# A change to a kernel

A Trainium2 kernel in raw Bass. Each change is traced through the code before it is run; then its result is given, and at the end why.

## The inputs

From the reference program:

~~~python
kernel_name = 'mk_recurrent_d2_jaxref_r8_2ba5a2'
~~~

The reference program's inputs, by name, type and shape:

~~~text
L0_attn_x: float32 [2, 1024, 128]
L0_attn_Wq: float32 [128, 128]
L0_attn_bq: float32 [128]
L0_attn_Wk: float32 [128, 128]
L0_attn_bk: float32 [128]
L0_attn_Wv: float32 [128, 128]
L0_attn_bv: float32 [128]
L0_attn_Wp: float32 [128, 128]
L0_attn_bp: float32 [128]
L0_attn_bias_table: float32 [249, 16]
L0_attn_temperature: float32 [1]
L0_ffn_router_w: float32 [8, 128]
L0_ffn_expert_bias: float32 [8]
L0_ffn_w1: float32 [8, 256, 128]
L0_ffn_w3: float32 [8, 256, 128]
L0_ffn_w2: float32 [8, 128, 256]
L0_ffn_sw1: float32 [2, 256, 128]
L0_ffn_sw3: float32 [2, 256, 128]
L0_ffn_sw2: float32 [2, 128, 256]
L1_attn_W_Q: float32 [128, 128]
L1_attn_W_K: float32 [128, 128]
L1_attn_W_V: float32 [128, 128]
L1_attn_W_O: float32 [128, 128]
L1_ffn_ln1_w: float32 [128]
L1_ffn_ln1_b: float32 [128]
L1_ffn_ln2_w: float32 [128]
L1_ffn_ln2_b: float32 [128]
L1_ffn_smha_sim: float32 [128, 8]
L1_ffn_smha_gates: float32 [8]
L1_ffn_q_proj: float32 [8, 128, 128]
L1_ffn_k_proj: float32 [8, 128, 128]
L1_ffn_v_proj: float32 [8, 128, 128]
L1_ffn_o_proj: float32 [8, 128, 128]
L1_ffn_moe_sim: float32 [128, 8]
L1_ffn_moe_gates: float32 [8]
L1_ffn_w1: float32 [8, 128, 128]
L1_ffn_w2: float32 [8, 128, 128]
~~~

## The kernel

This version passes the check below. Parts that the changes do not touch are left out, as marked.

~~~python
import math
from contextlib import ExitStack
import concourse.bass as bass
from concourse import mybir
F32 = mybir.dt.float32
BF16 = mybir.dt.bfloat16
F32R = mybir.dt.float32r
ALU = mybir.AluOpType
ACT = mybir.ActivationFunctionType
AX = mybir.AxisListType
P = 128
C = 128
# ... lines 13 to 15 left out
NC = TOK // 512
HEADS, HD = 16, 8
HG = 4
NG = HEADS // HG
GROUPS = BATCH * NG
KT = SEQ // P
PARTS = 3
PAIRS = HG // 2
HALVES = 2 * GROUPS
ROWS = 6 * HD
TROWS = ROWS + PARTS
Q_ROWS = ((0, 0, 3), (1, 3, 2), (2, 5, 1))
K_ROWS = ((0, 3), (3, 2), (5, 1))
RINGS, LEAD_RING = (3, 4), 2
ST_BANKS = (4, 3)
EXP = 8
FFN_SEQ = EXP + 2
UNITS = 2 * FFN_SEQ * NC
FFN_LAG = 3
LEAD_FROM, LEAD_REST = 10, 8
LEAD_SCORES = 2 * (UNITS - LEAD_FROM) + LEAD_REST
SCORES_A_HALF = 26
REL = 249
DREV = 384
NEG = -1.0e30
LN_EPS = 1e-5
class Chain:
    def __init__(self, eng, sem):
        self.eng, self.sem, self.n, self.term = eng, sem, 0, 0
    def link(self, ins):
        self.n += 1
        ins.then_inc(self.sem, 1)
        self.eng.wait_ge(self.sem, self.term + self.n)
    def enter(self, it, per):
        self.start, self.per, self.term = self.n, per, it * per
    def leave(self, iters):
        assert self.n - self.start == self.per, (self.n - self.start, self.per)
        self.n, self.term = self.start + self.per * iters, 0
def t_steps(layer, H):
    h = H % 2
    if layer == 0:
        return [(kt, 0) for kt in range(KT)]
    return [(kt, max(0, kt - 4 * h) * P) for kt in range(4 * h + 4)]
def s_units(layer, H):
    h = H % 2
    out = []
    for q in ((2, 3, 0, 1) if h == 0 else (4, 5, 6, 7)):
        width = SEQ if layer == 0 else (q + 1) * P
# ... lines 64 to 70 stand in the diff
    for what in first:
        if what[0] in ("S", "M") and n == 2:
            parts.append([])
            n = 0
        n += what[0] == "S"
        parts[-1].append(what)
    return parts
LAG = (1, 2)
COMBINE_AFTER, MAX_AFTER = 1, (8, 5)
GATE_HALF, COMB_HALF = 4, 7
TAIL = [(HALVES - 2, i) for i in range(4)] + [(HALVES - 1, i) for i in range(8)]
AHEAD = 16
def stands_before(layer, H, stream, ends):
    if layer == 0:
        upto = min(LEAD_SCORES + SCORES_A_HALF * H, KT * HG * 2 * HALVES // 2)
        return [n for n, what in enumerate(stream) if what[0] == "S"][upto - 1] + 1
    return ends[0] + 14 if H == 0 else ends[min(H + 1, HALVES - 1)] + 8
def s_stream(layer):
    stream, late, ends = [], [], []
    for H in range(HALVES):
        for n, what in enumerate(s_units(layer, H)):
            stream.append(what)
            late = [(name, K, k - 1) for name, K, k in late]
            stream += [(name, K) for name, K, k in late if k == 0]
            late = [x for x in late if x[2] > 0]
        ends.append(len(stream))
# ... lines 97 to 105 stand in the diff
    return what[5] + 60 if what[0] == "S" else 200
def s_plan(layer):
    stream, ends = s_stream(layer)
    marks = [min(stands_before(layer, H, stream, ends), len(stream)) if H + 1 < HALVES else len(stream) for H in range(HALVES)]
    plan = []
    for H in range(HALVES):
        part = stream[marks[H]:marks[H + 1] if H + 1 < HALVES else len(stream)]
        steps = t_steps(layer, H)
# ... lines 114 to 120 stand in the diff
            done += cost(what)
        if layer == 1 and H == COMB_HALF:
            here[2].append(("C",))
        plan.append(here)
    return stream[:marks[0]], plan
def ring_of(layer):
    first, plan = s_plan(layer)
    place, n = {}, 0
    for what in first + [w for H in plan for step in H for w in step]:
        if what[0] != "K":
            place[what] = n
            n += 1
    return place, n
def ring_banks(layer, first, count):
    lead = sum(what[0] != "K" for what in first) if layer == 0 else 0
    banks = [U % (LEAD_RING if U < lead else RINGS[layer]) for U in range(count)]
    before = [max((V for V in range(U) if banks[V] == banks[U]), default=None) for U in range(count)]
    return banks, before
TILES = BATCH * KT
VALUES_AT = 6
MULTIPLY = {}
for _n, (_first, _per) in enumerate(((7, 2), (11, 4), (15, 2), (19, 4))):
    for _e in range(EXP):
        MULTIPLY.setdefault(_first + _e // _per, []).append((_n, _e))
SUMS_AT = {12: 0, 14: 1, 20: 2, 22: 3}
STEPS = 23
CHAIN_0 = {"hs": 14, "stats": 15, "sqrt": 15, "norm": 16, "z": 17, "split": 19, "rows": 18, "logits": 19, "gate": 20, "comb": 21}
CHAIN_1 = {"hs": 22, "stats": 23, "sqrt": 23, "norm": 23, "z": 26, "split": 29, "rows": 28, "logits": 30, "gate": 31, "comb": 33}
def turn_places():
    order = []
    def chain(b, plan, n):
        if n == plan["hs"]:
            order.extend([("hs", 2 * b), ("hs", 2 * b + 1)])
        if n == plan["z"]:
            order.extend([("z", 2 * b), ("z", 2 * b + 1)])
        for name in ("rows", "logits", "comb"):
            if n == plan[name]:
                order.append((name, b))
    for i in range(STEPS + 2 * EXP):
        if 2 <= i < TILES + 2:
            order.extend([("P", i - 2, part) for part in range(1 + ((i - 2) % KT >= 4))])
        chain(0, CHAIN_0, i)
        chain(1, CHAIN_1, i)
    return {what: n for n, what in enumerate(order)}
TURN = turn_places()
def block_net(nc, a, out):
    ctx = ExitStack()
    with ctx:
# ... lines 169 to 176 left out
        sum_dram = [dram(f"sum_dram{l}", (HALVES, HG, 512), F32) for l in range(2)]
        drev_dram = dram("drev_dram", (NG, HG, 2, PARTS, DREV), BF16)
        comb_dram = [dram(f"comb_dram{n}", (P, P), F32) for n in range(3)]
        PS = ctx.enter_context(nc.psum_tensor("PS", [P, 8 * 512], F32))
        def bank(n, lo=0, hi=512):
            return PS[:, n * 512 + lo:n * 512 + hi]
# ... lines 183 to 239 left out
        Qs = [[bf(k, 4).rearrange("p (r t) -> p r t", r=PAIRS) for k in q_at[l]] for l in range(2)]
        Ks = [[bf(k, 4).rearrange("p (r t) -> p r t", r=PAIRS) for k in k_at[l]] for l in range(2)]
        ones_rows = bf(62, 2)[0:32 * PARTS, :]
        V = at(64, 8).rearrange("p (g k c) -> p g k c", g=GROUPS, k=KT)
# ... lines 244 to 248 left out
        Hst = [bf(k, 6).rearrange("p (r x c) -> p r x c", r=PAIRS, x=2 * PARTS) for k in (132, 138, 40, 16)]
# ... lines 250 to 339 left out
        att = [{n: sem(f"{n}{l}") for n in (
            "ld0", "ld1", "ld2", "ld3", "m_ld",
            "ring_full", "ring_free", "st_ps", "e_done", "av_done", "o_ev", "mx_ready", "mp_ready", "v_staged",
# ... lines 343 to 356 left out
        first_units, unit_plan, place, n_units, ring_bank, ring_before = [], [], [], [], [], []
        for l in range(2):
            first_part, planned = s_plan(l)
            first_units.append(first_part)
            unit_plan.append(planned)
            where, count = ring_of(l)
            place.append(where)
            n_units.append(count)
            banks, before = ring_banks(l, first_part, count)
            ring_bank.append(banks)
            ring_before.append(before)
        lead = lead_parts(first_units[0])
        assert len(lead) == UNITS + LEAD_REST // 2 and all(len(part) > 0 for part in lead[LEAD_FROM:])
        def row_bank(c):
            return (2, 1, 2, 3)[c]
        def st_bank(l, m, lo=0, hi=512):
            return bank(7 - ST_BANKS[l] + m % ST_BANKS[l], lo, hi)
# ... lines 374 to 383 left out
        def last_s(l, H):
            return max(place[l][w] for w in s_units(l, H)) + 1
# ... lines 386 to 389 left out
        def turn_bank(what, lo=0, hi=512):
# ... lines 391 to 410 left out
        def load_group(eng, l, G, pieces=range(4)):
            for piece in pieces:
                hh = piece // 2
                dr, rows, at_ = ((q_dram[l], ROWS, q_at[l]), (k_dram[l], TROWS, k_at[l]))[piece % 2]
                src = bass.AP(tensor=dr.tensor, offset=(G * HG + hh) * rows * SEQ,
                              ap=[[SEQ, rows], [2 * rows * SEQ, PAIRS], [1, SEQ]])
                dst = bf(at_[G], 4)[64 * hh:64 * hh + rows, :].rearrange("p (r t) -> p r t", r=PAIRS)
                eng.dma_start(dst, src).then_inc(att[l][f"ld{G // 2}"], 16)
# ... lines 419 to 438 left out
        def _(sp):
# ... lines 440 to 443 left out
            first += [(cols[:, k:k + 1], a[name].rearrange("(p a) -> p a", a=1)) for k, name in enumerate(("L0_attn_bq", "L0_attn_bk"))]
            first += [(temp, a["L0_attn_temperature"].partition_broadcast(P)), (bvb[:, :], a["L0_attn_bv"].partition_broadcast(P)),
                      (erow[:, 0, :], a["L0_ffn_expert_bias"].partition_broadcast(P))]
            assert len(first) == FIRST_LOADS
# ... lines 448 to 462 left out
            late += [(cols[:, k:k + 1], a[name].rearrange("(p a) -> p a", a=1)) for k, name in enumerate((
                "L0_attn_bp", "L1_ffn_ln1_w", "L1_ffn_ln1_b", "L1_ffn_ln2_w", "L1_ffn_ln2_b"), 2)]
            late += [(dst[:, 1, :], a[name]) for dst, name in ((wq, "L1_WQT"), (wk, "L1_WKT"), (wv, "L1_WVT"))]
            for l, name in enumerate(("L0_attn_Wp", "L1_WOT")):
                w_v = a[name].rearrange("(g j d) c -> j d g c", g=NG, j=HG)
                late += [(wo[32 * j:32 * j + HD, l, :, :], w_v[j]) for j in range(HG)]
            assert len(late) == LATE_LOADS
# ... lines 470 to 477 left out
            def max_rows(l, H):
                A, G, h = att[l], H // 2, H % 2
                sp.wait_ge(A["ring_free"], place[l]["M", H] + 1)
                if H:
                    sp.wait_ge(A["m_ld"], 64 * H)
                for j in range(HG):
                    row, first = 64 * (j % 2) + ROWS, 12 * (PAIRS * (j % 2) + j // 2)
# ... lines 485 to 499 left out
            def attention_feed(l, then):
# ... lines 501 to 505 left out
                for H in range(HALVES):
# ... lines 507 to 510 left out
                    if H + LAG[l] < HALVES:
                        max_rows(l, H + LAG[l])
                    then.get(H, nothing)()
                sums_out(l, HALVES - 1)
                sums_back(l, HALVES - 1)
# ... lines 516 to 533 left out
            def first_feed():
                A = att[0]
                for n, part in enumerate(lead):
                    if n < UNITS:
# ... lines 538 to 547 left out
                sp.wait_ge(h3_ps, UNITS)
                load_bias(3)
                for H in range(HALVES):
# ... lines 551 to 593 left out
            assert rw_at[6:] == (24, 40)
# ... lines 595 to 597 left out
            def comb_out():
                sp.wait_ge(att[1]["ring_free"], place[1]["C",] + 1)
                sp.dma_start(comb_dram[1], combT[:, :]).then_inc(comb_stored, 16)
                sp.wait_ge(comb_stored, 32)
            def rw_behind(H, *experts):
                sp.wait_ge(att[1]["st_ps"], HG * steps_before(1, H + 1))
# ... lines 604 to 607 left out
            sp.wait_ge(att[1]["st_ps"], HG * steps_before(1, HALVES))
# ... lines 609 to 612 left out
            sp.wait_ge(att[1]["r_done"], HALVES)
# ... lines 614 to 630 left out
        def _(pool):
# ... lines 632 to 661 left out
            def attention(l):
# ... lines 663 to 689 left out
                if l == 0:
                    for n, part in enumerate(lead):
# ... lines 692 to 694 left out
                        if n < UNITS:
                            gate_unit(n)
                    rest_of_sums()
                    for H in range(HALVES):
# ... lines 699 to 711 left out
                for H in range(HALVES):
                    if H % 2 == 0 and H // 2 + 1 < GROUPS:
                        stage(H // 2 + 1)
                    if H + LAG[l] < HALVES:
# ... lines 716 to 720 left out
                normalise(HALVES - 1)
# ... lines 722 to 767 left out
        def _(act):
# ... lines 769 to 773 left out
            def split_hi(l, b):
                part = slice(b * SEQ, (b + 1) * SEQ)
                pairs = ((q32b[b], qspb[b]), (k32b[b], kspb[b])) if l else (
                    (q32[:, part], qsp[:, :, part]), (k32[:, part], ksp[:, :, part]))
                for n, (src, dst) in enumerate(pairs):
                    act.wait_ge(q_ev if n == 0 else k_ev, 4 * l + 2 * b + 2)
                    s.activation(dst[:, 0, :], src, ACT.Copy).then_inc(hi_done, 1)
                for n, (src, dst) in enumerate(pairs):
# ... lines 782 to 790 left out
            def attention(l, loads):
# ... lines 792 to 800 left out
                if l == 0:
                    for k in range(2, UNITS):
                        gate_half(k)
                    act.wait_ge(y_done, UNITS)
                    for c in range(NC):
                        s.activation(n1T[:, chunk(c)], bank(4 + c), ACT.Silu).then_inc(y_ev, 1)
                for H in range(HALVES):
                    if H in loads:
                        loads[H]()
                    for i, (kt, off) in enumerate(t_steps(l, H)):
                        n = steps_before(l, H) + i
                        if l == 0 and H == HALVES - 1 and i == 6:
# ... lines 813 to 815 left out
                        for j in range(HG):
                            act.wait_ge(A["st_ps"], m + 1)
                            w = 512 - off
                            s.activation(Pr[:, m % 8, 0:w], st_bank(l, m, 0, w), ACT.Exp).then_inc(A["e_done"], 1)
# ... lines 820 to 826 left out
                evac(HALVES - 1)
# ... lines 828 to 873 left out
            def next_group(l, G, pieces=range(4)):
                if G % 2 and pieces[0] == 0:
                    act.wait_ge(att[l][f"ld{G // 2}"], 64)
# ... lines 877 to 910 left out
            def last_rows():
                act.wait_ge(comb_stored, 32)
                act.wait_ge(att[1]["st_ps"], HG * steps_before(1, HALVES - 2))
# ... lines 914 to 919 left out
            attention(1, {
# ... lines 921 to 924 left out
                HALVES - 2: last_rows})
# ... lines 926 to 1007 left out
            for b in range(BATCH):
                for u in range(2 * EXP):
                    U = 16 * b + u
                    if b == 0:
                        chain(1, CHAIN_1, STEPS + u)
                    act.wait_ge(i_ps, U + 1)
                    if U < 4:
                        act.wait_ge(ox_made, 4 * EXP)
                    else:
                        act.wait_ge(i_g, U - 3)
                    s.activation(ga[:, U % 4, :], bank(U % 4), ACT.Gelu).then_inc(i_gelu, 1)
# ... lines 1019 to 1025 left out
        def _(dve):
# ... lines 1027 to 1071 left out
            def split_rest(l, b):
                part = slice(b * SEQ, (b + 1) * SEQ)
                pairs = ((q32b[b], qspb[b]), (k32b[b], kspb[b])) if l else (
                    (q32[:, part], qsp[:, :, part]), (k32[:, part], ksp[:, :, part]))
                for n, (src, dst) in enumerate(pairs):
                    dve.wait_ge(hi_done, 4 * l + 2 * b + n + 1)
                    v.tensor_tensor(src, src, dst[:, 0, :], ALU.subtract).then_inc(rest_done, 1)
                for n, (src, dst) in enumerate(pairs):
# ... lines 1080 to 1094 left out
            def gate_first(n):
                lg, top2, act_mask, _, _ = gate_bufs(n)
                top(n, top2, lg)
                own.link(v.scalar_tensor_tensor(act_mask[:, :, :], top2[:, :, :], NEG, lg[:, :, :], ALU.mult, ALU.add))
            def gate_second(n):
                _, _, act_mask, gated, _ = gate_bufs(n)
# ... lines 1101 to 1105 left out
            def gate_shift(n):
                lg, top2, act_mask, gated, _ = gate_bufs(n)
# ... lines 1108 to 1118 left out
            def gate_weights(n):
                _, top2, _, gated, comb = gate_bufs(n)
# ... lines 1121 to 1214 left out
                    second_comb(b)
            def unit(x, end):
                if x < end:
                    if x == 0:
                        dve.wait_ge(att[1]["av_done"], steps_before(1, HALVES - 2))
                    if x >= 2:
                        dve.wait_ge(elo_made, x - 1)
                    unit_rows(dve, x)
                    tok = chunk(x // EXP)
                    v.tensor_tensor(Xe[x % 2], n1T[:, tok], rwb[x % EXP][:, tok], ALU.mult).then_inc(x_made, 1)
                if x >= 1 and x != EXP or x == end:
                    hi, lo = unit_x(x - 1)
                    dve.wait_ge(ehi_made, x)
                    v.tensor_tensor(lo, Xe[(x - 1) % 2], hi, ALU.subtract).then_inc(elo_made, 1)
            def attention(l):
                A = att[l]
                def sequence(units):
                    for what in units:
                        if what[0] == "K":
                            H = what[1]
                            par = H % 2
                            if two_halves(l, H):
                                dve.wait_ge(A["ring_free"], last_s(l, H))
                                v.tensor_tensor(mneg[:, par, :], mx[:, par, 0, :], mx[:, par, 1, :], ALU.min).then_inc(A["mx_ready"], 1)
                            continue
                        U = place[l][what]
                        dve.wait_ge(A["ring_full"], U + 1)
                        if what[0] == "S":
                            _, H, j, q, kh, w = what
                            n = 8 * (j % 2) + 4 * (j // 2) + q % 4
                            v.reduce_max(mx[:, H % 2, kh, n:n + 1], bank(ring_bank[l][U], 0, w), axis=AX.X, negate=True).then_inc(A["ring_free"], 1)
                        elif what[0] == "M":
                            H = what[1]
                            if H >= 2:
                                dve.wait_ge(A["m_ld"], 64 * (H - 1))
                            v.tensor_copy(mrow[:, H % 2, :], bank(ring_bank[l][U], 0, P)[0:48, :]).then_inc(A["ring_free"], 1)
                        else:
                            v.tensor_copy(combT[:, :], bank(ring_bank[l][U], 0, P)).then_inc(A["ring_free"], 1)
                def invert(H):
                    par = H % 2
                    dve.wait_ge(A["sum_in"], 16 * (H + 1))
                    if H >= 2:
                        dve.wait_ge(A["sum_out"], 16 * (H - 1))
# ... lines 1258 to 1266 stand in the diff
                    sequence(first_units[l][AHEAD:])
                for H in range(HALVES):
                    for i in range(len(t_steps(l, H))):
                        if l == 1 and H == GATE_HALF and i == 0:
                            gate_logits(1)
                        if l == 1 and H == GATE_HALF + 1 and i == 0:
                            gate_first(1)
                        if l == 1 and H == GATE_HALF + 1 and i == 3:
                            gate_second(1)
                        if l == 1 and H == GATE_HALF + 1 and i == 6:
                            gate_shift(1)
                        if l == 1 and H == GATE_HALF + 3 and i == 0:
                            gate_weights(1)
                        sequence(unit_plan[l][H][i])
                        if l == 1 and (H, i) in TAIL[:EXP + 1]:
                            unit(TAIL.index((H, i)), EXP)
                        if H >= 1 and i == sum_step(l, H):
                            invert(H - 1)
                return invert
            def x_ready(c):
                dve.wait_ge(x_in[c], 16)
            layer_norm(1, xtok, ztok, x_ready)
            dve.wait_ge(w_in, 16 * FIRST_LOADS)
            own.link(v.tensor_scalar(qscale, temp, 0.1, 10.0, ALU.max, ALU.min))
            own.link(v.tensor_scalar(qscale, qscale, math.sqrt(C), None, ALU.mult))
            own.link(v.reciprocal(qscale, qscale))
            dve.wait_ge(router_in, 32)
            own.link(v.memset(dfull[:, :], 0.0))
            own.link(v.tensor_scalar(dfull[:, DREV - 1 - REL:DREV - 1], tblr[:, :], tblr[:, 0:1], qscale[0:HEADS, :],
                                     ALU.subtract, ALU.mult))
            own.link(v.tensor_copy(dpart[:, 0, :], dfull[:, :]))
            own.link(v.tensor_tensor(dfull[:, :], dfull[:, :], dpart[:, 0, :], ALU.subtract))
            own.link(v.tensor_copy(dpart[:, 1, :], dfull[:, :]))
            v.tensor_tensor(dpart[:, 2, :], dfull[:, :], dpart[:, 1, :], ALU.subtract).then_inc(setup_done, 1)
            def values(l, first):
                for c in range(NC):
                    dve.wait_ge(v_ps, 4 * l + c + 1)
                    b, k0 = c // 2, 4 * (c % 2)
                    dst = V[:, b * NG:(b + 1) * NG, k0:k0 + 4, :].rearrange("p g k c -> p k g c")
                    src = bank(first + c).rearrange("p (k g c) -> p k g c", k=4, g=NG)
                    if l == 0:
                        bias = bvb[:, :].rearrange("p (g c) -> p g c", g=NG).unsqueeze(1).to_broadcast([P, 4, NG, 32])
                        v.tensor_tensor(dst, src, bias, ALU.add).then_inc(v_ev, 1)
# ... lines 1310 to 1385 left out
            dve.wait_ge(att[1]["av_done"], steps_before(1, HALVES))
# ... lines 1387 to 1389 left out
            for x in range(EXP, NC * EXP + 1):
                unit(x, NC * EXP)
                if x == EXP + 1:
                    invert_sums(HALVES - 1)
# ... lines 1394 to 1427 left out
            for b in range(BATCH):
                for u in range(2 * EXP):
                    U, e, c = 16 * b + u, u // 2, u % 2
                    if b == 0:
                        chain(1, CHAIN_1, STEPS + u)
                    dve.wait_ge(i_gelu, U + 1)
                    if U >= 4:
                        dve.wait_ge(i_used, U - 3)
                    dve.wait_ge(rw_in[e], (48 if e >= 6 else 32) + 16 * b)
                    v.tensor_tensor(gg[:, U % 4, :], ga[:, U % 4, :], rwb[e][:, chunk(2 * b + c)], ALU.mult).then_inc(i_g, 1)
# ... lines 1438 to 1446 left out
        def _(pe):
# ... lines 1448 to 1459 left out
            def project_qk(l, q_first, k_first, ready):
                for b in range(BATCH):
                    for w, first, done in ((wq, q_first, q_ps), (wk, k_first, k_ps)):
                        for c in (2 * b, 2 * b + 1):
                            ready(c)
                            mm(bank(first + c), w[:, l, :], xnT[:, 512 * c:512 * (c + 1)]).then_inc(done, 1)
# ... lines 1466 to 1493 left out
            def attention(l):
# ... lines 1495 to 1497 left out
                def s_adds(what, dst):
                    _, H, j, q, kh, w = what
                    G, pr, row = H // 2, j // 2, 64 * (j % 2)
                    if l == 0 and q < 2 and kh == 1:
                        h0 = 256 if q == 0 else 384
                        pieces = []
                        for part in range(PARTS):
                            for half in range(2):
                                rows = slice(64 - 64 * half, P - 64 * half) if (part, half) != (PARTS - 1, 1) else slice(0, P)
                                pieces.append((dst[rows, h0:512], flip_of(row, half)[:, rows], Hst[G % NG][row:row + 64, pr, PARTS * half + part, 0:512 - h0]))
                        return pieces
                    if l == 1 and q // 4 == kh:
                        return [(dst[:, w - P:w], m_[row:row + 64, :], o_[row:row + 64, :])
                                for m_, o_ in zip(*((mask_kq, mask_kq_sw), (identb, identb_sw)) if row == 0 else
                                                  ((mask_kq_sw, mask_kq), (identb_sw, identb)))]
                    return []
                def s_main(what, dst, alone):
                    _, H, j, q, kh, w = what
                    G, pr, row = H // 2, j // 2, 64 * (j % 2)
                    return mm(dst, Qs[l][G][row:row + ROWS, pr, q * P:(q + 1) * P], Ks[l][G][row:row + ROWS, pr, 512 * kh:512 * kh + w], stop=alone)
                def add_in_turn(adds, done):
                    for n in range(len(adds[0])):
                        for dst, weights, moving in (adds[0][n], adds[1][n]):
                            ins = mm(dst, weights, moving, start=False, stop=n == len(adds[0]) - 1)
                            if n == len(adds[0]) - 1:
                                ins.then_inc(done, 1)
                def wait_ring(U):
                    if ring_before[l][U] is not None:
                        pe.wait_ge(A["ring_free"], ring_before[l][U] + 1)
                def ring_unit(what):
                    if what[0] == "K":
                        return
                    U = place[l][what]
                    if what[0] == "S":
                        _, H, j, q, kh, w = what
                        if what == s_units(l, H)[0] and H % 4 == 0:
                            pe.wait_ge(A[f"ld{H // 4}"], 64)
                        if what == s_units(l, H)[0] and H % 4 == 2:
                            pe.wait_ge(A[f"ld{H // 4}"], 128)
                        if l == 0 and H % 2 == 0 and q < 2:
                            pe.wait_ge(h_ld[H // 2 % NG], 64)
                    elif what[0] == "M":
                        pe.wait_ge(A["mp_ready"], what[1] + 1)
                    else:
                        pe.wait_ge(comb_ready, 2)
                    if what[0] == "S":
                        dst = bank(ring_bank[l][U], 0, what[5])
                        adds = s_adds(what, dst)
                        if l == 1 or not adds:
                            wait_ring(U)
                            ins = s_main(what, dst, not adds)
                            for n, (dst, weights, moving) in enumerate(adds):
# ... lines 1550 to 1556 stand in the diff
                            s_main(what, dst, False)
                            wait_ring(U + 1)
                            s_main(other, dst2, False)
                            add_in_turn((adds, s_adds(other, dst2)), A["ring_full"])
                        return
                    wait_ring(U)
                    if what[0] == "M":
                        mm(bank(ring_bank[l][U], 0, P)[0:48, :], mparts[:, what[1] % 2, :], identb[:, :]).then_inc(A["ring_full"], 1)
                    else:
                        nc.tensor.transpose(bank(ring_bank[l][U], 0, P), gate_bufs(1)[4][:, :, :].rearrange("p e t -> p (e t)"),
                                            ident[:, :]).then_inc(A["ring_full"], 1)
                def st_adds(H, i, j, dst):
                    kt, off = t_steps(l, H)[i]
                    G, h, pr, row = H // 2, H % 2, j // 2, 64 * (j % 2)
                    wide = range(1 if kt == KT - 2 else 2) if l == 0 and h == 0 and kt >= KT - 2 else ()
                    if wide:
                        pieces = []
                        for q in wide:
                            x0 = P * (len(wide) - 1 - q)
                            for part in range(PARTS):
                                for half in range(2):
                                    cols = slice(64 - 64 * half, P - 64 * half)
                                    pieces.append((dst[:, q * P + cols.start:q * P + cols.stop],
                                                   Hst[G % NG][row:row + 64, pr, PARTS * half + part, x0:x0 + P], flip_of(row, half)[:, cols]))
                        return pieces
                    if l == 1 and kt * P == 512 * h + off:
                        return [(dst[:, 0:P], o_[row:row + 64, :], m_[row:row + 64, :])
                                for o_, m_ in zip(*((identb, identb_sw), (mask_kq, mask_kq_sw)) if row == 0 else
                                                  ((identb_sw, identb), (mask_kq_sw, mask_kq)))]
                    return []
                def st_main(H, i, j, alone):
                    kt, off = t_steps(l, H)[i]
                    G, pr, row = H // 2, j // 2, 64 * (j % 2)
                    m = HG * (steps_before(l, H) + i) + j
                    if m >= ST_BANKS[l]:
                        pe.wait_ge(A["e_done"], m - ST_BANKS[l] + 1)
                    elif l == 0 and m:
                        pe.wait_ge(y_ev, m)
                    q0 = 512 * (H % 2) + off
                    return mm(st_bank(l, m, 0, 512 - off), Ks[l][G][row:row + TROWS, pr, kt * P:(kt + 1) * P],
                              Qs[l][G][row:row + TROWS, pr, q0:q0 + 512 - off], stop=alone)
                def st_step(H, i, j):
                    m = HG * (steps_before(l, H) + i) + j
                    adds = st_adds(H, i, j, st_bank(l, m))
                    if l == 1 or not adds:
                        ins = st_main(H, i, j, not adds)
                        for n, (dst, weights, moving) in enumerate(adds):
                            ins = mm(dst, weights, moving, start=False, stop=n == len(adds) - 1)
                        ins.then_inc(A["st_ps"], 1)
                    elif j % 2 == 0:
# ... lines 1607 to 1612 stand in the diff
                    G = H // 2
                    n = steps_before(l, H) + i
                    pe.wait_ge(A["e_done"], HG * (n + 1))
                    if l == 0 and n == 0:
                        pe.wait_ge(y_ev, NC)
                    if i == 0:
                        pe.wait_ge(A["v_staged"], G + 1)
                        if H:
                            pe.wait_ge(A["o_ev"], H)
                    for j in range(HG):
                        ins = mm(PS[32 * j:32 * (j + 1), 7 * 512 + off:8 * 512], Vst[:, G % 2, kt, j, :],
                                 Pr[:, (HG * n + j) % 8, 0:512 - off], start=i == 0, stop=i == len(steps) - 1)
                    ins.then_inc(A["av_done"], 1)
                if l == 0:
                    for n, part in enumerate(lead):
                        if n == 4:
                            comb_T(0, 1)
                        if n == LEAD_FROM:
# ... lines 1631 to 1640 stand in the diff
                    for what in first_units[l][:AHEAD]:
                        ring_unit(what)
                    transposes(lambda t: zz[:, t, :], 4, lambda c: pe.wait_ge(z_ready, 8 + c + 1))
                    pe.wait_ge(tr_ev, 20)
                    gate_rows(1, n1T, 4, 6)
                    pe.wait_ge(ss_ready, 1)
                    for what in first_units[l][AHEAD:]:
                        ring_unit(what)
                before = None
                for H in range(HALVES):
                    pe.wait_ge(A["m_ld"], 64 * (H + 1))
# ... lines 1652 to 1657 stand in the diff
                                av_step(*before)
                            for what in todo[n * j // HG:n * (j + 1) // HG]:
                                ring_unit(what)
# ... lines 1661 to 1668 stand in the diff
                if i == 0:
                    pe.wait_ge(att[0]["ring_free"], n_units[0])
                    pe.wait_ge(att[0]["r_done"], HALVES // 2)
                if i < 4:
                    c = i // 2
                    for g in (2 * (i % 2), 2 * (i % 2) + 1):
                        ins = mm(bank(c), wo[:, 0, g, :], OT[:, g, 512 * c:512 * (c + 1)], start=g == 0, stop=g == NG - 1)
                    if i % 2:
                        ins.then_inc(att[0]["pj_ps"], 1)
                if i in (3, 4):
                    token_rows(i - 3)
            def token_rows(c):
                pe.wait_ge(att[0]["pj_ev"], c + 1)
                transposes(lambda t: xT[:, t * P:(t + 1) * P], row_bank(c) - c, nothing, (c,))
            def nothing(c):
                pass
            def queries_keys(b):
                for w, first, done in ((wq, (4, 0)[b], q_ps), (wk, (6, 2)[b], k_ps)):
                    for c in range(2):
                        mm(bank(first + c), w[:, 1, :], xnT[:, 1024 * b + 512 * c:1024 * b + 512 * (c + 1)]).then_inc(done, 1)
            def token_values(b):
                for c in range(2):
                    for k in range(4):
                        t = KT * b + 4 * c + k
                        ins = mm(bank((0, 6)[b] + c, P * k, P * (k + 1)), xnT[:, t * P:(t + 1) * P], wv[:, 1, :])
                    ins.then_inc(v_ps, 1)
            def expert_unit(x, projections=range(3)):
                n, e = x // EXP, x % EXP
                if 0 in projections:
                    if x == 0:
                        pe.wait_ge(ew_split, 12)
                        pe.wait_ge(att[1]["ring_free"], n_units[1])
                    pe.wait_ge(elo_made, x + 1)
                for p in projections:
                    ins = split_mm(bank(4 * (n % 2) + p), [w_e_hi[p][:, e, :], w_e_lo[p][:, e, :]], unit_x(x),
                                   start=e == 0, stop=e == EXP - 1)
                if 2 in projections:
                    ins.then_inc(x_used, 1)
            def project_out(l, c, dst):
                pe.wait_ge(att[l]["r_done"], 15 if l == 0 else (8, 8, 15, 16)[c])
                if l == 0 and c == 3:
                    pe.wait_ge(last_norm, 1)
                for g in range(NG):
                    ins = mm(dst, wo[:, l, g, :], OT[:, (c // 2) * NG + g, 512 * (c % 2):512 * (c % 2 + 1)],
# ... lines 1713 to 1735 left out
            def linear_product(k):
                if k:
                    pe.wait_ge(u_made, k)
                split_mm(bank(3), [w_r[:, expert_of(k) % 2, h, columns(k, 256)] for h in range(2)], tokens_of(k)).then_inc(h3_ps, 1)
# ... lines 1740 to 1752 left out
            pe.wait_ge(att[0]["o_ev"], HALVES)
# ... lines 1754 to 1758 left out
            pe.wait_ge(att[0]["e_done"], HG * steps_before(0, HALVES))
# ... lines 1760 to 1780 left out
            for x in range(EXP, NC * EXP):
                if x == EXP:
                    project_out(1, 0, bank(3))
                    pe.wait_ge(att[1]["o_ev"], HALVES)
                    project_out(1, 1, bank(7))
                    pe.wait_ge(att[1]["e_done"], HG * steps_before(1, HALVES))
# ... lines 1787 to 1804 left out
            def scores(i):
# ... lines 1806 to 1880 left out
            for i in range(STEPS):
                if i < TILES:
                    scores(i)
# ... lines 1884 to 1902 left out
            for b in range(BATCH):
                pe.wait_ge(n2lo_made, 2 * (b + 1))
                for u in range(2 * EXP + MOE_LAG):
                    if u < 2 * EXP:
                        U, e, c = 16 * b + u, u // 2, u % 2
                        if U >= 4:
                            pe.wait_ge(i_gelu, U - 3)
                        split_mm(bank(U % 4), [w_e_hi[4][:, e, :], w_e_lo[4][:, e, :]],
# ... lines 1911 to 1956 left out
~~~

## The check

Each version is built for the chip and then run in the instruction-level simulator with its race detector on. The run must end, and the outputs must be finite and agree with the reference within bounds. A version can fail by a data race, a semaphore race, a deadlock, NaN or inf, wrong values, a read of memory that it has not written, or a refusal by the build. The simulator fills memory that was never written with NaN and refuses most reads of bytes that still belong to an earlier tile.

## Change 1, to the kernel above

~~~diff
--- before.py
+++ after.py
@@ -64,7 +64,7 @@
         for kh in range(2):
             w = min(512, width - 512 * kh)
             if w > 0:
-                out += [("S", H, 2 * pr + hh, q, kh, w) for pr in range(PAIRS) for hh in range(2)]
+                out += [("S", H, 2 * pr + hh, q, kh, w) for pr in range(PAIRS) for hh in ((1, 0), (0, 1))[layer]]
     return out
 def lead_parts(first):
     parts, n = [[] for _ in range(LEAD_FROM)] + [[]], 0
@@ -97,9 +97,15 @@
         late += [("K", H, COMBINE_AFTER), ("M", H, MAX_AFTER[layer])]
     return stream + [(name, K) for name, K, k in late], ends
 def first_of_pair(what):
+    return what[0] == "S" and what[2] % 2 == 1
+def second_of_pair(what):
     return what[0] == "S" and what[2] % 2 == 0
-def second_of_pair(what):
-    return what[0] == "S" and what[2] % 2 == 1
+def by_pairs(step):
+    pairs, n = [[], []], -1
+    for what in step:
+        n += first_of_pair(what)
+        pairs[max(n, 0)].append(what)
+    return pairs
 def two_halves(layer, H):
     return layer == 0 or H % 2 == 1
 def cost(what):
@@ -114,7 +120,7 @@
         t_total, total = sum(512 - off for _, off in steps), sum(cost(x) for x in part)
         here, done, i, t_done = [[] for _ in steps], 0, 0, 512 - steps[0][1]
         for what in part:
-            while i < len(steps) - 1 and done * t_total >= total * t_done and not (layer == 0 and second_of_pair(what)):
+            while i < len(steps) - 1 and done * t_total >= total * t_done and (layer == 1 or first_of_pair(what)):
                 i += 1
                 t_done += 512 - steps[i][1]
             here[i].append(what)
@@ -1258,9 +1264,9 @@
                     v.reciprocal(rsums[:, par, :], sums[:, par, :]).then_inc(A["sum_inv"], 1)
                 if l == 0:
                     for n, part in enumerate(lead):
-                        sequence(part)
                         if 4 <= n < UNITS:
                             ffn_unit(n)
+                        sequence(part)
                 else:
                     sequence(first_units[l][:AHEAD])
                     gate_raw(1)
@@ -1550,7 +1556,7 @@
                                 ins = mm(dst, weights, moving, start=False, stop=n == len(adds) - 1)
                             ins.then_inc(A["ring_full"], 1)
                         elif first_of_pair(what):
-                            other = what[:2] + (what[2] + 1,) + what[3:]
+                            other = what[:2] + (what[2] - 1,) + what[3:]
                             assert place[l][other] == U + 1
                             dst2 = bank(ring_bank[l][U + 1], 0, what[5])
                             wait_ring(U)
@@ -1607,6 +1613,17 @@
                         st_main(H, i, j, False)
                         st_main(H, i, j + 1, False)
                         add_in_turn((adds, st_adds(H, i, j + 1, st_bank(l, m + 1))), A["st_ps"])
+                def both(H, i, j, what):
+                    U = place[l][what]
+                    _, HS, js, q, kh, w = what
+                    assert j % 2 != js % 2
+                    if what == s_units(l, HS)[0] and HS % 4 == 0:
+                        pe.wait_ge(A[f"ld{HS // 4}"], 64)
+                    if what == s_units(l, HS)[0] and HS % 4 == 2:
+                        pe.wait_ge(A[f"ld{HS // 4}"], 128)
+                    st_main(H, i, j, True).then_inc(A["st_ps"], 1)
+                    wait_ring(U)
+                    s_main(what, bank(ring_bank[l][U], 0, w), True).then_inc(A["ring_full"], 1)
                 def av_step(H, i):
                     steps = t_steps(l, H)
                     kt, off = steps[i]
@@ -1631,10 +1648,10 @@
                             pe.wait_ge(cb_ev, 1)
                         if n < UNITS:
                             gate_product(n)
+                        if n < UNITS:
+                            linear_product(n)
                         for what in part:
                             ring_unit(what)
-                        if n < UNITS:
-                            linear_product(n)
                         if FFN_LAG <= n < UNITS + FFN_LAG:
                             down_product(n - FFN_LAG)
                 else:
@@ -1652,6 +1669,26 @@
                     for i in range(len(t_steps(l, H))):
                         todo = unit_plan[l][H][i]
                         n = len(todo)
+                        if l == 0:
+                            for p, units in enumerate(by_pairs(todo)):
+                                scores = [what for what in units if what[0] == "S"]
+                                together = scores and not st_adds(H, i, 0, st_bank(0, 0)) and not s_adds(scores[0], bank(0))
+                                while units and units[0][0] != "S":
+                                    ring_unit(units.pop(0))
+                                for j in (2 * p, 2 * p + 1):
+                                    if together:
+                                        both(H, i, j, scores[j % 2])
+                                    else:
+                                        st_step(H, i, j)
+                                    if j == 2 and before:
+                                        av_step(*before)
+                                for what in units:
+                                    if not (together and what[0] == "S"):
+                                        ring_unit(what)
+                            before = (H, i)
+                            if H == HALVES - 1:
+                                first_projection(i)
+                            continue
                         for j in range(HG):
                             st_step(H, i, j)
                             if j == 2 and before:
@@ -1661,8 +1698,6 @@
                             if l == 1 and (H, i) in TAIL[2:EXP + 2] and j != 2:
                                 expert_unit(TAIL.index((H, i)) - 2, {0: (0,), 1: (1,), 3: (2,)}[j])
                         before = (H, i)
-                        if l == 0 and H == HALVES - 1:
-                            first_projection(i)
                 av_step(*before)
                 pe.wait_ge(A["ring_free"], n_units[l])
             def first_projection(i):
~~~

### Trace

1. The diff, hunk by hunk.
 - `s_units`: layer 0 emits the odd head of a pair before the even one.
 - `first_of_pair`/`second_of_pair` swap; `by_pairs` is new and returns two lists.
 - `s_plan`: in layer 0 a step may advance only at the first unit of a pair.
 - DVE lead: `ffn_unit(n)` now precedes `sequence(part)`.
 - `ring_unit`: the partner head becomes `what[2] - 1`.
 - New `both`: one `st_main` (banks 3..6, `st_ps`) and one `s_main` (ring banks, `ring_full`).
 - PE lead: `linear_product(n)` (bank 3, `h3_ps`) moves before the ring units.
 - PE layer 0 steps are issued by pair; `first_projection` moves inside that branch.

2. Order and `place`. For a layer 0 half, the units of one (q, kh) are j = 1, 0, 3, 2. For j = 1 the partner is j = 0, appended next. K of the previous half is inserted after one S, so it can stand between the two, but `ring_of` skips K. Thus `assert place[l][other] == U + 1` holds. M comes after eight S, which is a pair boundary. The DVE column `n = 8 * (j % 2) + 4 * (j // 2) + q % 4` comes from the head, so reordering does not move a result.

3. Can `by_pairs` overflow its two lists? Assume SEQ 1024 and four chunks, as KT = 8 steps and the 16 halves suggest: UNITS = 80 and LEAD_SCORES = 148. Each H from 0 to 13 gets 26 scores, 13 pairs of cost 2 * 572 = 1144. A step spans total/8, 1859 without extras and 1909 with one K and one M. Pair starts lie at least 1144 apart, so a window of 1909 holds at most two. Starts such as 0, 1144, 2288 give two, then one or two. H = 14 begins at score 512, so it holds only K15 and M15; H = 15 is empty. No third list is needed.

4. Does a step ever start with the second of a pair? `stands_before` cuts at 148 + 26H scores, always even, and `s_plan` advances only on `first_of_pair`. So `scores` has length 0 or 2, odd head first. In `both`, j = 0 takes `scores[0]` (odd) and j = 1 takes `scores[1]` (even); the same holds for j = 2, 3. `assert j % 2 != js % 2` holds.

5. `together` tests only j = 0 and the first score. `st_adds` is non-empty in layer 0 for h == 0 and kt >= 6 whatever j is; `s_adds` depends on q and kh, equal within a pair. Bias additions are therefore never skipped. In the other branch `st_step` treats even j as a pair and does nothing for odd j, and `ring_unit` issues a whole pair at its first unit.

6. PSUM in `both`. The ST tile is bank 3 + m % 4; the score tile is bank U % 3 after the lead, so 0..2. Opposite head parity puts one operand at row 0 and the other at row 64. The Trainium skill's PSUM page warns that different row tiles must not write one bank together; here the banks are disjoint. `wait_ring(U)` orders the score against the earlier DVE read, `e_done` orders the ST tile. Both matmuls use start and stop, so each clears only its own bank.

7. Loads. `both` repeats the `ld` waits on the first unit of a half, now j = 1, q = 2 for even halves, which is `scores[0]`. The omitted `h_ld` wait serves only the bias pieces, absent when `together`. Heads j = 2, 3 follow later on the same queue.

8. The av place. `if j == 2 and before: av_step(*before)` still follows j = 2. For a biased step the j = 3 tile is already out by then; it needs `e_done` m - 3, from the previous step's ACT work. Bank 7 and `Pr` are guarded by `e_done` and `o_ev` as printed.

9. M15. With costs of 200 each, the old plan put K15 in step 0 and M15 in step 4 of H = 14; now both are in step 0, and `while units and units[0][0] != "S"` issues M15 before that step's ST tiles. Is there a cycle? PE waits `mp_ready` 16, which needs DVE's K15; K15 needs `ring_free` at `last_s`, finished in H = 13. DVE then waits for M15 before `invert(13)`. A cycle needs Pool to await `sum_inv` before preparing M15; that order is in lines left out. M5 already starts H = 2.

10. The lead, PE against DVE. PE: `gate_product(n)`, `linear_product(n)`, ring part n, `down_product(n - 3)`. DVE: `ffn_unit(n)`, `sequence(part n)`. `linear_product(n)` waits `u_made` n, taken to come from unit n - 1, already passed on DVE. Unit n needs `h3_ps`, now issued before part n.

11. A part can be M, S, S over two ring banks. Its third unit needs M's bank back, which DVE gives only after `ffn_unit(n)`. Moving `linear_product` first removes the evident cycle, since otherwise PE would sit in the ring while DVE waited for `h3_ps`. `down_product(n - 4)` was issued a trip earlier; a wait inside `ffn_unit(n)` for n - 3 would close a cycle, but that body is left out.

12. Pool in the lead runs part n's work, then `gate_unit(n)`. If it waits there for the mx_ready of a K in that same part, and `ffn_unit(n)` waits for `gate_unit(n)`, the new DVE order would hang: K now follows `ffn_unit(n)`. If Pool acts at M, the K is parts earlier and nothing cycles. Both bodies are left out, so this stays open.

13. End of lead. Bank 3's last linear product is read by unit 79 on DVE, before parts 80 to 83, whose ring waits PE passes before ST m = 0. At n = 0..3 `ffn_unit` is not called in this loop, so that order is unchanged there. `first_projection(i)` still follows each step of the last half.

14. Forecast: the printed banks, counts and semaphore orders close. The riskiest access is the paired score write in `both`, closed by `wait_ring(U)` with disjoint bank ranges. The remaining risk is a hang through the unprinted Pool order against `ffn_unit`; no printed line establishes it.

Verdict before the run: it passes the check (chance of passing: 66 in 100).

### Result

The version passed the check. It also gave the right result on a Trainium2 chip.

## Why change 1 passed

A near version failed with a data race:

~~~text
PsumBankConflict: PSUM bank conflict (core 0): DVE READ(PS) and the earlier PE WRITE(PS) both use PSUM bank 1, partitions 0-31, and nothing orders them: the earlier instruction is PE instruction #1175 and engine DVE is only synchronized with PE instructions through #1172.
Prior Instruction I-9547 :  PE Matmult wait:S[ring_free0]>=203 out=[dt.float32@PS_set+512:[[4096, 48], [1, 128]]] in=[dt.bfloat16@identb_set:[[128, 128], [1, 128]], dt.bfloat16@mparts_set+48:[[96, 128], [1, 48]]] start_tensor_calc=True stop_tensor_calc=True tile_size=(128, 64) tile_position=(0, 0)  update:S[ring_full0]++1
[cut]
~~~

From that version to this one:

~~~diff
--- before.py
+++ after.py
@@ -1674,4 +1674,6 @@
                                 scores = [what for what in units if what[0] == "S"]
                                 together = scores and not st_adds(H, i, 0, st_bank(0, 0)) and not s_adds(scores[0], bank(0))
+                                while units and units[0][0] != "S":
+                                    ring_unit(units.pop(0))
                                 for j in (2 * p, 2 * p + 1):
                                     if together:
~~~

The weak place is M5. `stands_before` cuts layer 0 at score 148 + 26·2 = 200, and M5 follows that score, so the part for H = 2 begins with M5. Its place is 200 + 5 = 205, in bank 205 % 3 = 1, and its `wait_ring` asks for `ring_free` 203.

DVE takes units by count: `dve.wait_ge(A["ring_full"], U + 1)`. PE must therefore issue ring units in `place` order. `by_pairs` puts the leading M5 in `pairs[0]` with two scores. `while units and units[0][0] != "S":` issues it before `both` issues the scores at places 206 and 207.

The near version lacks only that loop. There `both` runs first. The first score raises `ring_full` to 206, the value DVE awaits for M5, and nothing orders DVE's read of bank 1 after M5's matmul. The message agrees: the M matmul waits `S[ring_free0]>=203`, writes `PS_set+512`, and is PE #1175, while DVE is synchronized only through #1172. By issue order #1172 is likely that first score.

The rule is the code's count-in-order handshake. The bank conflict is the message's, and the Trainium skill's PSUM page agrees that TensorE and VectorE must not meet in one bank and quadrant. M15 stands in a part with no scores, so nothing can overtake it. The near version on a chip: not run.

The trace in hindsight. The forecast was right. Step 5 ends too broadly: `st_step` pairs heads at even j, and `ring_unit` pairs units at the first, only where there are bias pieces; under `if l == 1 or not adds:` each is issued alone, odd j included. Step 9 came closest to the fault: it quoted the `while` line and noted "M5 already starts H=2", but used the line only to ask about a cycle at M15. It did not ask what `ring_full` would count if scores overtook M5, and step 14 named `wait_ring(U)` as the closing line instead.

The run settles the doubts of steps 9, 11 and 12: no hang arose from M15 or from `ffn_unit(n)` preceding `sequence(part)`, in the simulator or in the chip run. Those doubts rested on Pool and `ffn_unit` bodies that are left out. Step 13's reading of unit 79 rested on left-out lines too, and step 3 rested on assumed sizes; M5's `ring_free` 203 in the message fits them.

To carry over. When a change reissues units that a consumer recognises only by a semaphore count, check that every unit, including an odd one at the head of a part, is still issued in the numbered order the consumer waits for.
